# A change to a kernel

A Trainium2 kernel in Tile for eight cores. Each change is traced through the code before it is run; then its result is given, and at the end why.

## The inputs

From the reference program:

~~~python
kernel_name = 'mk_cond_resid_d2_seqx_r4_b4075b'
~~~

The reference program's inputs, by name, type and shape, before any split over the cores:

~~~text
x: bfloat16 [64, 64, 256]
cond_1024: bfloat16 [64, 256]
L0_cond_weight: bfloat16 [512, 512]
L0_cond_bias: bfloat16 [512]
L1_cond_gate_w: bfloat16 [768, 4]
L1_cond_gate_b: bfloat16 [4]
L1_cond_time_w: bfloat16 [256, 8]
L1_cond_time_b: bfloat16 [8]
L1_cond_ew1: bfloat16 [4, 256, 1024]
L1_cond_eb1: bfloat16 [4, 1024]
L1_cond_ew2: bfloat16 [4, 1024, 256]
L1_cond_eb2: bfloat16 [4, 256]
L1_cond_sw1: bfloat16 [256, 1024]
L1_cond_sb1: bfloat16 [1024]
L1_cond_sw2: bfloat16 [1024, 256]
L1_cond_sb2: bfloat16 [256]
~~~

## The kernel

This version passes the check below.

~~~python
import numpy as np
from contextlib import ExitStack
import concourse.bass as bass
from concourse import mybir
from concourse.libnrt import PhysicalAddress
from concourse.replica_groups import get_dma_mask_from_physical, logical_to_physical_core_id
BF = mybir.dt.bfloat16
F32 = mybir.dt.float32
ALU = mybir.AluOpType
ACT = mybir.ActivationFunctionType
ENG = mybir.EngineType
AX = mybir.AxisListType
TB = 8
T = 64
U = 256
E = 4
HEAD = 21
GROUPS = [(0, 6), (6, 13), (13, 21), (21, 28), (28, 35), (35, 42), (42, 50), (50, 57), (57, 64)]
COL = 0.513
WINDOW = 632.0
MM = 27.0
W1 = {4: 2, 0: 6, 1: 9, 3: 13, 2: 17}
W2 = {4: 4, 0: 8, 1: 11, 3: 15, 2: 19}
BLOCKS = [(0, 16), (16, 32), (32, 48), (48, 57), (57, 64)]
def live(g):
    t0, t1 = GROUPS[g]
    drop = (2,) if t1 <= HEAD else (1,) if t0 >= HEAD and t1 <= 2 * HEAD else ()
    return [e for e in (0, 1, 3, 2) if e not in drop]
def input_shard_spec():
    ax = ("core_a", "core_b", "hbm")
    return {"x": (ax, None, None), "cond_1024": (ax, None)}
def kernel(tc, ins, outs):
    nc = tc.nc
    out = outs[0]
    ng = len(GROUPS)
    with ExitStack() as es:
        cp = es.enter_context(tc.sbuf_pool(name="const", bufs=1))
        wk = es.enter_context(tc.sbuf_pool(name="work", bufs=2))
        x = ins["x"]
        xtok = cp.tile([128, 4, U], BF, name="xtok")
        w0 = cp.tile([128, 4, 512], BF, name="w0")
        w0d = ins["L0_cond_weight"][:, :].rearrange("(k p) n -> p k n", p=128)
        h0 = cp.tile([TB, U], BF, name="h0")
        brow = cp.tile([128, 512], BF, name="brow")
        rows = cp.tile([128, 128], BF, name="rows")
        def load_x(g, eng):
            eng.dma_start(out=xtok[:, g, :], in_=x[:, 16 * g:16 * g + 16, :].rearrange("b t u -> t b u"))
        nc.sync.dma_start(out=w0[:, 2:4, :], in_=w0d[:, 2:4, :])
        nc.scalar.dma_start(out=w0[:, 0:2, :], in_=w0d[:, 0:2, :])
        load_x(0, nc.sync)
        nc.scalar.dma_start(out=h0[:], in_=ins["cond_1024"][:, :])
        nc.vector.memset(brow[:], 0.0)
        nc.vector.memset(brow[0:1, 0:256], 1.0)
        nc.scalar.dma_start(out=brow[1:2, :], in_=ins["L0_cond_bias"][None, :])
        nc.scalar.preload_act_table_set("gelu_apprx_tanh_and_others")
        ident = cp.tile([128, 128], BF, name="ident")
        warm = cp.tile([128, 512], BF, name="warm")
        nc.gpsimd.memset(warm[:], 0.0)
        nc.gpsimd.memset(ident[:], 1.0)
        nc.gpsimd.affine_select(out=ident[:], in_=ident[:], compare_op=ALU.is_equal, fill=0.0, base=0,
                                pattern=[[-1, 128]], channel_multiplier=1)
        ones = cp.tile([128, 128], BF, name="ones")
        nc.gpsimd.memset(ones[:], 1.0)
        D0 = [[cp.tile([128, 8, 4], F32, name=f"d0_{q}{i}") for i in range(2)] for q in range(2)]
        for q in range(2):
            for i in range(2):
                nc.gpsimd.memset(D0[q][i][:, :, 0], 0.0)
                nc.gpsimd.memset(D0[q][i][:, :, 1], -1.0)
                nc.gpsimd.memset(D0[q][i][:, :, 3], 1.0)
        for g in range(1, 4):
            load_x(g, nc.sync)
        nc.vector.memset(rows[:], 0.0)
        w1 = [cp.tile([128, 2, 1024], BF, name=f"w1_{e}") for e in range(5)]
        w2 = [cp.tile([128, 8, U], BF, name=f"w2_{e}") for e in range(5)]
        for e in (4, 0, 1, 3, 2):
            a, b = (ins["L1_cond_sw1"][:, :], ins["L1_cond_sw2"][:, :]) if e == 4 else (ins["L1_cond_ew1"][e, :, :], ins["L1_cond_ew2"][e, :, :])
            nc.sync.dma_start(out=w1[e][:], in_=a.rearrange("(k p) n -> p k n", p=128))
            nc.sync.dma_start(out=w2[e][:], in_=b.rearrange("(k p) n -> p k n", p=128))
        rx = [cp.tile([64, u1 - u0, U], BF, name=f"rx{b}") for b, (u0, u1) in enumerate(BLOCKS)]
        nc.gpsimd.dma_start(out=rows[0:32, :], in_=ins["L1_cond_eb1"][:, :].rearrange("e (c p) -> (e c) p", p=128))
        nc.gpsimd.dma_start(out=rows[32:40, :], in_=ins["L1_cond_sb1"][:].rearrange("(c p) -> c p", p=128))
        nc.gpsimd.dma_start(out=rows[40:48, :], in_=ins["L1_cond_eb2"][:, :].rearrange("e (c p) -> (e c) p", p=128))
        nc.gpsimd.dma_start(out=rows[48:50, :], in_=ins["L1_cond_sb2"][:].rearrange("(c p) -> c p", p=128))
        gw = cp.tile([128, 6, E], BF, name="gw")
        nc.gpsimd.dma_start(out=gw[:], in_=ins["L1_cond_gate_w"][:, :].rearrange("(a p) e -> p a e", p=128))
        tw = cp.tile([128, 2, 8], BF, name="tw")
        nc.gpsimd.dma_start(out=tw[:], in_=ins["L1_cond_time_w"][:, :].rearrange("(k p) e -> p k e", p=128))
        gb = cp.tile([TB, 12], BF, name="gb")
        nc.gpsimd.dma_start(out=gb[:, 0:4], in_=ins["L1_cond_gate_b"][None, :].broadcast_to([TB, 4]))
        nc.gpsimd.dma_start(out=gb[:, 4:12], in_=ins["L1_cond_time_b"][None, :].broadcast_to([TB, 8]))
        GT = cp.tile([128, 4, 2, E], BF, name="GT")
        gs = cp.tile([128, 6, E], F32, name="gs")
        nc.gpsimd.tensor_scalar(out=gs[:, 0:2, :], in0=gw[:, 0:2, :], scalar1=1.0 / 64, scalar2=None, op0=ALU.mult)
        nc.gpsimd.tensor_scalar(out=gs[:, 2:6, :], in0=gw[:, 2:6, :], scalar1=1.0 / 43, scalar2=None, op0=ALU.mult)
        nc.gpsimd.tensor_tensor(out=GT[:, 0], in0=gs[:, 0:2, :], in1=gs[:, 2:4, :], op=ALU.add)
        nc.gpsimd.tensor_tensor(out=GT[:, 1], in0=gs[:, 0:2, :], in1=gs[:, 4:6, :], op=ALU.add)
        nc.gpsimd.tensor_tensor(out=gs[:, 0:2, :], in0=gs[:, 0:2, :], in1=gs[:, 2:4, :], op=ALU.add)
        nc.gpsimd.tensor_tensor(out=GT[:, 2], in0=gs[:, 0:2, :], in1=gs[:, 4:6, :], op=ALU.add)
        nc.gpsimd.tensor_scalar(out=GT[:, 3], in0=GT[:, 2], scalar1=0.5, scalar2=None, op0=ALU.mult)
        for b in range(len(BLOCKS)):
            nc.gpsimd.tensor_copy(rx[b][:, 0, 0:4], GT[0:64, 3, 0, :])
        xT = cp.tile([128, 2, T * TB], BF, name="xT")
        hT0 = cp.tile([128, 2, TB], BF, name="hT0")
        H0 = cp.tile([128, 2, TB], BF, name="H0")
        rowsT = cp.tile([128, 50], F32, name="rowsT")
        D1 = [cp.tile([128, 16, 4], F32, name=f"d1_{i}") for i in range(2)]
        hist = cp.tile([128, T, 16, 4], BF, name="hist")
        x1T = cp.tile([128, 2, T * TB], BF, name="x1T")
        base = cp.tile([128, 2, T * TB], BF, name="base")
        ysb = [cp.tile([128, 2, T * TB], BF, name=f"y{e}") for e in range(E)]
        prod = [cp.tile([128, 2, T * TB], BF, name=f"pr{e}") for e in range(E)]
        mine = [cp.tile([128, U], BF, name=f"mine{b}") for b in range(len(BLOCKS))]
        S = cp.tile([128, 5, 16], BF, name="S")
        nc.gpsimd.memset(prod[2][:, :, 0:HEAD * TB], 0.0)
        nc.gpsimd.memset(prod[1][:, :, HEAD * TB:2 * HEAD * TB], 0.0)
        pR = es.enter_context(tc.psum_pool(name="pR", bufs=1))
        R = [[pR.tile([128, T, TB], F32, name=f"R{j}{q}") for q in range(2)] for j in range(2)]
        banks = [pR.tile([128, 512], F32, name=f"bank{i}") for i in range(4)]
        idle = list(range(4))
        act_q, dve_q, pe_q, pre_q, l1_q, l2_q = [], [], [], [], [], []
        def take(shape):
            i = idle.pop(0)
            n = int(np.prod(shape))
            v = banks[i][:, 0:n]
            return i, v if len(shape) == 1 else v.rearrange("p (a b) -> p a b", a=shape[0])
        clock = [0]
        def xpose(g, cut):
            bk, p = take([2, 128])
            for k in range(2):
                nc.tensor.matmul(p[:, k, :], lhsT=xtok[:, g, k * 128:(k + 1) * 128], rhs=ident[:], start=True, stop=True)
            def copy(c0, c1):
                nc.vector.tensor_copy(xT[:, :, g * 128 + c0:g * 128 + c1], p[:, :, c0:c1])
                if c1 == 128:
                    idle.append(bk)
                    have[g] = clock[0]
            for c0, c1 in zip((0,) + cut, cut + (128,)):
                dve_q.append((200.0, lambda c0=c0, c1=c1: copy(c0, c1)))
        def pre(j, q, t0, t1, first):
            o = R[j][q][:, t0:t1, :]
            col = slice(j * 256 + q * 128, j * 256 + q * 128 + 128)
            res = []
            for i, (lhsT, rhs) in enumerate(((w0[:, 0, col], xT[:, 0, t0 * TB:t1 * TB]), (w0[:, 1, col], xT[:, 1, t0 * TB:t1 * TB]),
                                             (brow[:, col], ones[:, 0:(t1 - t0) * TB]))):
                res.append(((t1 - t0) * TB / 2.4 + 3, lambda: have.get(t0 // 16, 99) < clock[0],
                            lambda i=i, lhsT=lhsT, rhs=rhs: nc.tensor.matmul(o, lhsT=lhsT, rhs=rhs, start=first and i == 0, stop=False, skip_group_check=True)))
            return res
        have = {}
        always = lambda: True
        free = lambda: len(idle) > 0
        def keep_warm(n):
            for _ in range(n):
                nc.tensor.matmul(banks[idle[0]][:], lhsT=warm[:, 0:128], rhs=warm[:], start=True, stop=True)
        with tc.manual_schedule(engines={ENG.PE, ENG.DVE}):
            keep_warm(8)
            nc.vector.tensor_scalar(out=w0[:, 2:4, :], in0=w0[:, 2:4, :], scalar1=0.5, scalar2=None, op0=ALU.mult)
            xpose(0, (64,))
            hb0, p = take([2, TB])
            for k in range(2):
                nc.tensor.matmul(p[:, k, :], lhsT=h0[:, k * 128:(k + 1) * 128], rhs=ident[0:TB, 0:TB], start=True, stop=True)
            keep_warm(1)
            dve_q.pop(0)[1]()
            nc.vector.tensor_scalar(out=H0[:], in0=p, scalar1=2.0, scalar2=None, op0=ALU.mult)
            nc.vector.tensor_copy(D1[0][:, :, 1:3], p.rearrange("p k b -> p (k b)")[:, :, None].to_broadcast([128, 16, 2]))
            dve_q.append((80.0, lambda: (nc.vector.tensor_copy(hT0[:], p), idle.append(hb0))))
            hflat = hT0[:].rearrange("p k b -> p (k b)")
            for q in range(2):
                for j in range(2):
                    for _, _, go in pre(j, q, 0, 8, True):
                        go()
        def ffn(g):
            t0, t1 = GROUPS[g]
            s = slice(t0 * TB, t1 * TB)
            n = (t1 - t0) * TB
            cpb = 4
            mm = max(25.0, n * COL)
            blocks = [b for b, (u0, u1) in enumerate(BLOCKS) if u0 < t1 and t0 < u1]
            hs, p1, p2, done, last = {}, {}, {}, {}, {}
            by_dve = {}
            on_dve = lambda e, c: by_dve.get((e, c // cpb))
            def bias(e, c):
                def go():
                    if c % cpb == 0:
                        if tail:
                            by_dve[e, c // cpb] = not gate and not dve_q and clk["DVE"] < clk["PE"] + 300.0
                        else:
                            by_dve[e, c // cpb] = sum(i[0] for i in dve_q) < 190 and clock[0] < T - 2
                        p1[e] = take([cpb, n])
                    if c == 0:
                        hs[e] = wk.tile([128, 8, 104], BF, name="hs", bufs=4)
                        done[e] = []
                        last[e] = 0
                    if on_dve(e, c):
                        return 0.0
                    r0 = e * 8 + c
                    nc.tensor.matmul(p1[e][1][:, c % cpb:c % cpb + 2, :], lhsT=rows[:], rhs=ident[:, r0:r0 + 2, None].to_broadcast([128, 2, n]),
                                     start=(c % cpb == 0), stop=False, skip_group_check=True)
                return (2 * n * COL, lambda: c % cpb or (len(idle) > 1 and clock[0] >= W1[e]), go,
                        lambda: 0.0 if c % cpb else free_at.get(idle[0], 0.0) if len(idle) > 1 else None)
            def l1(e, c, k):
                def go():
                    nc.tensor.matmul(p1[e][1][:, c % cpb, :], lhsT=w1[e][:, k, c * 128:c * 128 + 128], rhs=x1T[:, k, s],
                                     start=(on_dve(e, c) and c % cpb == 0 and k == 0), stop=(k == 1), skip_group_check=True)
                    if c % cpb == cpb - 1 and k == 1:
                        bk, pt = p1[e]
                        o = hs[e][:, c + 1 - cpb:c + 1, 0:n]
                        def gelu(src, slot):
                            if slot == "l1":
                                idle.append(bk)
                                free_at[bk] = clk["ACT"] + 150.0
                            nc.scalar.activation(out=o, in_=src, func=ACT.Gelu_apprx_tanh)
                            done[e].append(clk["ACT"] + 174.0 if tail else 0.0)
                            last[e] = clock[0]
                        def add():
                            r0 = e * 8 + c + 1 - cpb
                            hb = wk.tile([128, cpb, 104], F32, name="hb", bufs=3)
                            idle.append(bk)
                            free_at[bk] = clk["DVE"] + 150.0
                            nc.vector.tensor_tensor(out=hb[:, :, 0:n], in0=pt, in1=rowsT[:, r0:r0 + cpb, None].to_broadcast([128, cpb, n]), op=ALU.add)
                            act_q.append((cpb * n / 1.2 + 52.0, lambda: gelu(hb[:, :, 0:n], "hb"), clock[0], 9999.0))
                        if on_dve(e, c):
                            dve_q.append((cpb * n / 0.96 + 65.0, add))
                        else:
                            act_q.append((cpb * n / 1.2 + 52.0, lambda: gelu(pt, "l1"), clock[0], off[0]))
                return (mm, always, go, lambda: 0.0)
            def l2(e, m, c):
                def ready():
                    return c > 0 or (clock[0] >= W2[e] and len(done.get(e, ())) == 8 // cpb and last[e] < clock[0] and (m == 1 or len(idle) > 0))
                def go():
                    if m == 0 and c == 0:
                        p2[e] = take([2, n])
                    bk, pt = p2[e]
                    nc.tensor.matmul(pt[:, m, :], lhsT=w2[e][:, c, m * 128:m * 128 + 128], rhs=hs[e][:, c, 0:n], start=(c == 0), stop=(c == 7))
                    if m == 1 and c == 7:
                        def evac():
                            idle.append(bk)
                            free_at[bk] = clk["DVE"] + 150.0
                            for b in blocks:
                                todo[b, e] -= 1
                                got[b, e] = clk["DVE"] + 128.0
                            if e == 4:
                                for k in range(2):
                                    nc.vector.scalar_tensor_tensor(out=base[:, k, s], in0=pt[:, k, :], scalar=rowsT[:, 48 + k:49 + k], in1=x1T[:, k, s],
                                                                   op0=ALU.add, op1=ALU.add)
                            else:
                                nc.vector.tensor_tensor(out=ysb[e][:, :, s], in0=pt, in1=rowsT[:, 40 + 2 * e:42 + 2 * e, None].to_broadcast([128, 2, n]), op=ALU.add)
                        dve_q.append(((2 * n if e == 4 else 2 * n) / 0.96 + (130.0 if e == 4 else 65.0), evac))
                def when():
                    if m == 0 and c == 0 and not idle or len(done.get(e, ())) <= c // cpb:
                        return None
                    return max(done[e][c // cpb], free_at.get(idle[0], 0.0) if m == 0 and c == 0 else 0.0)
                return (mm, ready, go, when)
            for e in [4] + live(g):
                for c0 in range(0, 8, cpb):
                    l1_q.extend(bias(e, c) for c in range(c0, c0 + cpb, 2))
                    l1_q.extend(l1(e, c, k) for c in range(c0, c0 + cpb) for k in range(2))
                l2_q.extend(l2(e, m, c) for m in range(2) for c in range(8))
        todo = {(b, e): sum(u0 < t1 and t0 < u1 and e in [4] + live(g) for g, (t0, t1) in enumerate(GROUPS))
                for b, (u0, u1) in enumerate(BLOCKS) for e in range(5)}
        off = [0.0]
        tail = []
        got = {}
        free_at = {}
        clk = {"PE": 250.0, "ACT": 250.0, "DVE": 250.0}
        def run_pe(budget):
            off[0] = 216.0
            while True:
                for src in (pe_q, l2_q, l1_q):
                    if src and budget >= 0.6 * src[0][0] and src[0][1]():
                        break
                else:
                    return budget
                cost, _, go = src.pop(0)[:3]
                if go() == 0.0:
                    continue
                off[0] += cost
                budget -= cost
        def run_act(until):
            at = 566.0
            while act_q:
                cost, go, step, ready = act_q[0]
                start = at if step < clock[0] else max(at, ready + 200.0)
                if start + cost > until:
                    break
                act_q.pop(0)
                go()
                at = start + cost
        def run_dve(at):
            while dve_q and at + dve_q[0][0] <= 1500.0:
                cost, go = dve_q.pop(0)
                go()
                at += cost
        def x1_of(g):
            s = slice(*GROUPS[g])
            for k in range(2):
                v = lambda a: a[:, k, GROUPS[g][0] * TB:GROUPS[g][1] * TB].rearrange("p (t b) -> p t b", b=TB)
                nc.vector.scalar_tensor_tensor(out=v(x1T), in0=hist[:, s, k * TB:(k + 1) * TB, 3], scalar=0.5, in1=v(xT), op0=ALU.mult, op1=ALU.add)
        def region_sum(i, a, t0, t1):
            with nc.allow_low_precision(reason="fp32 sums, rounded once as matmul operands"):
                nc.vector.reduce_sum(S[:, i, :].rearrange("p (k b) -> p k b", b=TB), a[:, :, t0 * TB:t1 * TB].rearrange("p k (t b) -> p k b t", b=TB), axis=AX.X)
        def last_sum():
            with nc.allow_low_precision(reason="fp32 sums, rounded once as matmul operands"):
                nc.vector.reduce_sum(S[:, 4, :], hist[:, 57:62, :, 3].rearrange("p t j -> p j t"), axis=AX.X)
        smod = cp.tile([TB, 8], F32, name="smod")
        silu = cp.tile([128, 2, TB], BF, name="silu")
        th = cp.tile([128, 16], F32, name="th")
        def mod_act():
            nc.scalar.activation(out=th[:], in_=hflat, func=ACT.Tanh, scale=0.5)
        def mod_dve():
            nc.vector.tensor_scalar(out=th[:], in0=th[:], scalar1=0.5, scalar2=0.5, op0=ALU.mult, op1=ALU.add)
            nc.vector.tensor_tensor(out=silu[:].rearrange("p k b -> p (k b)"), in0=th[:], in1=hflat, op=ALU.mult)
        pm = []
        def mod_pe():
            bk, pt = take([8])
            pm.append(pt[0:TB, :])
            for k in range(2):
                nc.tensor.matmul(pm[0], lhsT=silu[:, k, :], rhs=tw[:, k, :], start=(k == 0), stop=(k == 1))
            def fin():
                idle.append(bk)
                nc.vector.tensor_tensor(out=smod[:], in0=pm[0], in1=gb[:, 4:12], op=ALU.add)
            g2 = cp.tile([TB, 4], F32, name="g2")
            dve_q.append((80.0, fin))
            dve_q.append((200.0, lambda: nc.vector.tensor_scalar(out=smod[:, 0:4], in0=smod[:, 0:4], scalar1=1.0, scalar2=None, op0=ALU.add)))
            dve_q.append((200.0, lambda: nc.vector.tensor_tensor(out=g2[:], in0=smod[:, 0:4], in1=gb[:, 0:4], op=ALU.mult)))
            dve_q.append((200.0, lambda: nc.vector.tensor_tensor(out=smod[:, 4:8], in0=smod[:, 4:8], in1=g2[:], op=ALU.add)))
        def rows_pe():
            bk, pr = take([128])
            nc.tensor.matmul(pr, lhsT=rows[:], rhs=ident[:], start=True, stop=True)
            def fin():
                idle.append(bk)
                nc.vector.tensor_copy(rowsT[:], pr[:, 0:50])
            dve_q.append((110.0, fin))
        pz, pzb = [], []
        def gate_mm(r, k, lhsT, first=False, last=False):
            if not pz:
                pzb[:], pt = [idle[0]], take([E])[1]
                pz.append(pt[0:TB, :])
            nc.tensor.matmul(pz[0], lhsT=lhsT, rhs=GT[:, r, k, :], start=first, stop=last, skip_group_check=True)
        def gate_early():
            res = []
            for i, r in enumerate((0, 1, 2, 2, 3)):
                for k in range(2):
                    first = i == 0 and k == 0
                    res.append((MM, free if first else always, lambda r=r, k=k, i=i, first=first: gate_mm(r, k, S[:, i, k * TB:(k + 1) * TB], first=first)))
            return res
        def gate_late(t):
            for k in range(2):
                gate_mm(3, k, hist[:, t, k * TB:(k + 1) * TB, 3], last=(t == T - 1 and k == 1))
        gend = {t1: g for g, (t0, t1) in enumerate(GROUPS)}
        gend = {t1: g for g, (t0, t1) in enumerate(GROUPS)}
        with tc.manual_schedule(engines={ENG.PE, ENG.Activation, ENG.DVE}):
            for t in range(T):
                clock[0] = t
                par = t % 2
                for k in range(2):
                    rhs = H0[:, k, :] if t == 0 else hist[:, t - 1, k * TB:(k + 1) * TB, 3]
                    for q in range(2):
                        for j in range(2):
                            col = j * 256 + q * 128
                            nc.tensor.matmul(R[j][q][:, t, :], lhsT=w0[:, 2 + k, col:col + 128], rhs=rhs,
                                             start=False, stop=True, skip_group_check=True)
                for q in range(2):
                    nc.scalar.activation(out=D0[q][par][:, :, 2], in_=R[0][q][:, t, :], func=ACT.Tanh, scale=0.5)
                    nc.scalar.activation(out=D1[par][:, q * TB:(q + 1) * TB, 0:4:3].rearrange("p i j -> p j i"),
                                         in_=R[1][q][:, t, None, :].to_broadcast([128, 2, TB]), func=ACT.Tanh)
                for q in range(2):
                    nc.vector.tensor_tensor_scan(out=hist[:, t, q * TB:(q + 1) * TB, :].rearrange("p i j -> p (i j)"),
                                                 data0=D0[q][par][:].rearrange("p i j -> p (i j)"),
                                                 data1=D1[par][:, q * TB:(q + 1) * TB, :].rearrange("p i j -> p (i j)"),
                                                 initial=0.0, op0=ALU.mult, op1=ALU.add)
                if t == 0:
                    for g in range(4):
                        for q in range(2):
                            for j in range(2):
                                pre_q += pre(j, q, max(8, 16 * g), 16 * g + 16, False)
                if 1 <= t <= 3:
                    pe_q.append((110.0, free, lambda g=t: xpose(g, ())))
                if t == 1:
                    act_q.append((110.0, mod_act, 0, 0.0))
                if t == 2:
                    dve_q.append((150.0, mod_dve))
                if t == 40:
                    pe_q.insert(0, (2 * MM, free, mod_pe))
                if t == 3:
                    pe_q.append((56.0, free, rows_pe))
                for i, at, a, t0, t1 in ((0, 22, x1T, 0, 21), (1, 44, x1T, 21, 42), (3, 47, xT, 57, 64), (2, 57, x1T, 42, 57)):
                    if t == at:
                        dve_q.append((61.0 + 16 * (t1 - t0), lambda i=i, a=a, t0=t0, t1=t1: region_sum(i, a, t0, t1)))
                if t == 61:
                    dve_q.insert(0, (160.0, last_sum))
                if t == 62:
                    pe_q[0:0] = gate_early()
                if t == 63:
                    pe_q.insert(0, (2 * MM, always, lambda: gate_late(62)))
                npre = 0
                while npre < min(3, len(pre_q)) and pre_q[npre][1]():
                    npre += 1
                left = run_pe(WINDOW - 66.0 * npre)
                if left > 270 and t > 0 and idle:
                    keep_warm(2 if left > 530 else 1)
                for _ in range(npre):
                    pre_q.pop(0)[2]()
                a_load, d_load = sum(i[0] for i in act_q), sum(i[0] for i in dve_q) + (130.0 + 16 * (GROUPS[gend[t + 1]][1] - GROUPS[gend[t + 1]][0]) if t + 1 in gend else 0.0)
                by_act = t + 1 < T and d_load > 453.0 - 370.0 * (a_load <= 485.0) and d_load - 540.0 > a_load - 620.0
                run_act(1065.0 if by_act else 1195.0)
                at = 960.0
                if by_act:
                    nc.scalar.activation(out=D1[1 - par][:, :, 1:3], in_=hist[:, t, :, 3:4].to_broadcast([128, 16, 2]), func=ACT.Copy, scale=0.5)
                elif t + 1 < T:
                    nc.vector.tensor_scalar(out=D1[1 - par][:, :, 1:3], in0=hist[:, t, :, 3:4].to_broadcast([128, 16, 2]), scalar1=0.5, scalar2=None,
                                            op0=ALU.mult)
                    at = 1047.0
                if t + 1 in gend:
                    g = gend[t + 1]
                    x1_of(g)
                    at += 130.0 + 2 * TB * (GROUPS[g][1] - GROUPS[g][0])
                    ffn(g)
                run_dve(at)
        wv = cp.tile([128, E, TB], BF, name="wv")
        def gate_ops():
            V = nc.vector
            til = lambda n, sh: cp.tile(sh, F32, name=n)
            z, d, q, den, pr, rank = (til(n, [TB, E]) for n in ("z", "d", "q", "den", "pr", "rank"))
            m, s2, gt, both = til("m", [TB, 1]), til("s2", [TB, 1]), til("gt", [TB, E, E]), til("both", [TB, 2 * E])
            wd = cp.tile([TB, E, TB], BF, name="wd")
            res = []
            def op(name, deps, go, cost=73.0, eng="DVE"):
                res.append((name, deps, go, cost, eng))
            op("z", ["pz"], lambda: V.tensor_tensor(out=z[:], in0=pz[0], in1=smod[:, 0:4], op=ALU.mult))
            op("z2", ["z"], lambda: V.tensor_tensor(out=z[:], in0=z[:], in1=smod[:, 4:8], op=ALU.add))
            op("m", ["z2"], lambda: V.reduce_max(m[:], z[:], axis=AX.X))
            op("c0", ["z2"], lambda: V.tensor_tensor(out=gt[:, 0, :], in0=z[:], in1=z[:, 0:1].to_broadcast([TB, E]), op=ALU.is_gt))
            op("d", ["m"], lambda: V.tensor_scalar(out=d[:], in0=z[:], scalar1=m[:, 0:1], scalar2=None, op0=ALU.subtract), 131.0)
            op("q", ["d"], lambda: nc.scalar.activation(out=q[:], in_=d[:], func=ACT.Tanh, scale=0.5), 97.0, "ACT")
            for e in range(1, E):
                op("c", ["z2"], lambda e=e: V.tensor_tensor(out=gt[:, e, 0:e], in0=z[:, 0:e], in1=z[:, e:e + 1].to_broadcast([TB, e]), op=ALU.is_ge))
                op("c", ["z2"], lambda e=e: V.tensor_tensor(out=gt[:, e, e:E], in0=z[:, e:E], in1=z[:, e:e + 1].to_broadcast([TB, E - e]), op=ALU.is_gt))
            op("rank", ["c"], lambda: V.reduce_sum(rank[:], gt[:], axis=AX.X), 85.0)
            op("den", ["q"], lambda: V.tensor_scalar(out=den[:], in0=q[:], scalar1=-1.0, scalar2=1.0, op0=ALU.mult, op1=ALU.add))
            op("rec", ["den"], lambda: V.reciprocal(den[:], den[:]), 94.0)
            op("pr", ["rec"], lambda: V.scalar_tensor_tensor(out=pr[:], in0=q[:], scalar=1.0, in1=den[:], op0=ALU.add, op1=ALU.mult))
            op("both", ["pr", "rank"], lambda: V.scalar_tensor_tensor(out=both[:, 0:E], in0=rank[:], scalar=1.5, in1=pr[:], op0=ALU.is_lt, op1=ALU.mult))
            op("both2", ["pr"], lambda: V.tensor_scalar(out=both[:, E:2 * E], in0=pr[:], scalar1=1e-8, scalar2=None, op0=ALU.mult))
            op("s2", ["both", "both2"], lambda: V.reduce_sum(s2[:], both[:], axis=AX.X))
            op("rec2", ["s2"], lambda: V.reciprocal(s2[:], s2[:]))
            op("wd", ["rec2"], lambda: V.scalar_tensor_tensor(out=wd[:], in0=both[:, 0:E, None].to_broadcast([TB, E, TB]), scalar=s2[:, 0:1],
                                                              in1=ident[0:TB, None, 0:TB].to_broadcast([TB, E, TB]), op0=ALU.mult, op1=ALU.mult), 163.0)
            pw = banks[pzb[0]][:, 0:E * TB].rearrange("p (e b) -> p e b", e=E)
            op("pw", ["wd"], lambda: nc.tensor.matmul(pw, lhsT=ones[0:TB, 0:128], rhs=wd[:], start=True, stop=True), 125.0, "PE")
            def spread():
                V.tensor_copy(wv[:], pw)
                idle.append(pzb[0])
                free_at[pzb[0]] = clk["DVE"] + 150.0
            op("wv", ["pw"], spread, 98.0)
            return res
        regions = {0: [(0, 512)], 1: [(0, 168), (336, 512)], 2: [(168, 512)], 3: [(0, 512)]}
        nb = len(BLOCKS)
        made = {}
        def product(b, e):
            for lo, hi in regions[e]:
                lo, hi = max(lo, BLOCKS[b][0] * TB), min(hi, BLOCKS[b][1] * TB)
                if lo < hi:
                    nt = (hi - lo) // TB
                    v = lambda a: a[:, :, lo:hi].rearrange("p k (t b) -> p k t b", b=TB)
                    nc.vector.tensor_tensor(out=v(prod[e]), in0=v(ysb[e]), in1=wv[:, e, None, None, :].to_broadcast([128, 2, nt, TB]), op=ALU.mult)
        def combine(b, i):
            c0, c1 = BLOCKS[b][0] * TB, BLOCKS[b][1] * TB
            if b not in po:
                po[b] = take([U])
            bk, pt = po[b]
            a = base if i == 4 else prod[i]
            added[b].append(i)
            for k in range(2):
                nc.tensor.matmul(pt[0:c1 - c0, k * 128:(k + 1) * 128], lhsT=a[:, k, c0:c1], rhs=ident[:],
                                 start=(len(added[b]) == 1 and k == 0), stop=(len(added[b]) == 5), skip_group_check=True)
            if len(added[b]) == 5:
                def copy():
                    nc.scalar.copy(mine[b][0:c1 - c0, :], pt[0:c1 - c0, :])
                    idle.append(bk)
                    free_at[bk] = clk["ACT"] + 150.0
                act_q.insert(0, (264.0, copy))
        po, added = {}, {b: [] for b in range(nb)}
        with tc.manual_schedule(engines={ENG.PE, ENG.Activation, ENG.DVE}):
            gate_late(T - 1)
            gate = gate_ops()
            tail.append(True)
            ends = {"pz": 386.0 + 70.0}
            lat = {"PE": 200.0, "ACT": 150.0, "DVE": 128.0}
            queues = {"ACT": [(i, 0.0) for i in act_q], "DVE": [(i, 0.0) for i in dve_q]}
            act_q.clear()
            dve_q.clear()
            def run(eng, start, cost, go):
                clk[eng] = start + cost
                go()
                for name, q in (("ACT", act_q), ("DVE", dve_q)):
                    queues[name] += [(i, clk[eng] + lat[eng]) for i in q]
                    q.clear()
            while True:
                best = []
                for k, (name, deps, go, cost, eng) in enumerate(gate):
                    if any(g[4] == eng for g in gate[:k]):
                        continue
                    if all(x in ends for x in deps) and not any(x == g[0] for g in gate for x in deps):
                        best.append((max([clk[eng]] + [ends[x] for x in deps]), -1, eng, cost, go, ("gate", k)))
                hold = min([i[0] for i in best if i[2] == "DVE"], default=1e9)
                for eng in ("ACT", "DVE"):
                    if queues[eng]:
                        (item, at) = queues[eng][0]
                        start = max(clk[eng], at)
                        if eng == "ACT" or start + item[0] < hold + 60.0:
                            best.append((start, 0, eng, item[0], item[1], ("queue", eng)))
                if not gate:
                    for b in range(nb):
                        if (b, 4) not in made and todo[b, 4] == 0:
                            made[b, 4] = got.get((b, 4), 0.0) + 50.0
                    ready = [(b, e) for b in range(nb) for e in range(E) if todo[b, e] == 0 and (b, e) not in made]
                    if ready:
                        b, e = ready[0]
                        n = (BLOCKS[b][1] - BLOCKS[b][0]) * TB
                        best.append((max(clk["DVE"], got.get((b, e), 0.0), ends["wv"]), 1, "DVE", 70.0 + n * 1.04, lambda b=b, e=e: product(b, e), ("made", (b, e))))
                    nxt = min((b for b in range(nb) if len(added[b]) < 5), default=nb)
                    if nxt < nb and (added[nxt] or idle):
                        terms = [(made[nxt, e], e) for e in range(5) if (nxt, e) in made and e not in added[nxt]]
                        if terms:
                            at, e = min(terms)
                            best.append((max(clk["PE"], at + 50.0, 0.0 if added[nxt] else free_at.get(idle[0], 0.0)), 0, "PE", 132.0, lambda e=e: combine(nxt, e), None))
                for r, q in ((1, l2_q), (2, l1_q)):
                    if q and q[0][3]() is not None:
                        best.append((max(clk["PE"], q[0][3]()), r, "PE", q[0][0], q[0][2], ("pe", q)))
                if not best:
                    break
                start, _, eng, cost, go, kind = min(best, key=lambda i: i[:2])
                if kind and kind[0] == "pe":
                    kind[1].pop(0)
                if kind and kind[0] == "queue":
                    queues[eng].pop(0)
                if kind and kind[0] == "made":
                    made[kind[1]] = start + cost + 128.0
                old = clk[eng]
                run(eng, start, cost, lambda: (None if go() != 0.0 else clk.__setitem__(eng, old)))
                if kind and kind[0] == "gate":
                    ends[gate[kind[1]][0]] = clk[eng] + lat[eng]
                    del gate[kind[1]]
        with tc.collective(replica_groups=[list(range(8))], shared_outs=[r[:] for r in rx], sems=nb) as cc:
            for arm in tc.SwitchCoreId([ENG.Pool, ENG.SP], n=128):
                rank = arm.logical % 8
                root = PhysicalAddress.from_phys(logical_to_physical_core_id(arm.logical - rank))
                spread = lambda phys: [i for i in range(16) if get_dma_mask_from_physical(phys, root.phys) >> i & 1]
                if rank:
                    engines = spread(arm.pa.phys)
                    for b, (u0, u1) in enumerate(BLOCKS):
                        cc.remote_dma_fused([bass.RemoteDMATransfer(
                            pieces=[([bass.Src(mine[b][8 * t:8 * t + 8, :])],
                                     [bass.Dst(rx[b][8 * rank:8 * rank + 8, t, :], rid=arm.pa.rid, pnc=root.pnc, write_sem=cc.sems[b].sem)])
                                    for t in range(j, u1 - u0, len(engines))], dma_engine_mask=1 << i) for j, i in enumerate(engines) if j < u1 - u0])
                else:
                    cc.wait_entry_barrier(synchronizes=[r[:] for r in rx])
                    for b, (u0, u1) in enumerate(BLOCKS):
                        n = sum(min(u1 - u0, len(spread(logical_to_physical_core_id(arm.logical + r)))) for r in range(1, 8))
                        cc.wait_inc(cc.sems[b], n, acquire=[rx[b][:]])
                    with tc.manual_schedule(engines={ENG.SP}):
                        for b, (u0, u1) in enumerate(BLOCKS):
                            nc.sync.dma_start(out=out[0:8, u0:u1, :].rearrange("b t u -> t b u"), in_=mine[b][0:(u1 - u0) * TB, :])
                            nc.sync.dma_start(out=out[8:64, u0:u1, :], in_=rx[b][8:64, :, :])
~~~

## The check

Each version is built for the chip and then run in the instruction-level simulator with its race detector on. The run must end, and the outputs must be finite and agree with the reference within bounds. A version can fail by a data race, a semaphore race, a deadlock, NaN or inf, wrong values, a read of memory that it has not written, or a refusal by the build. The simulator fills memory that was never written with NaN and refuses most reads of bytes that still belong to an earlier tile. Tile gives a tile its slot at its first write; tiles of one tag take their slots in the order in which the code first writes them, while other ready work may be reordered; a deadlock over slots is found when the kernel is built. The race detector takes semaphore waits and drains, with what follows from them, as order. Queue order serves between TensorE's matmuls and transposes, except in the row-tile case below; on another engine it does not order a compute instruction's write after an earlier compute instruction's read, whatever the distance. It also counts as data races, when nothing orders them, two engines on one PSUM bank and 32-partition quadrant, reads included; two matmuls from different row tiles of one tiling mode into one bank and quadrant; and two Pool instructions in which different Q7 cores both read or both write the same 16 partitions, the cores being counted from each operand's start partition. A wait on an engine's compute instruction covers its earlier compute instructions. Most reads of SBUF or PSUM bytes last written under another tensor's name are refused, padding included.

## Change 1, to the kernel above

~~~diff
--- before.py
+++ after.py
@@ -181,12 +181,12 @@
                 def go():
                     if c % cpb == 0:
                         if tail:
-                            by_dve[e, c // cpb] = not gate and not dve_q and clk["DVE"] < clk["PE"] + 300.0
+                            by_dve[e, c // cpb] = not gate and len(l1_q) > 20 and clk["DVE"] < clk["PE"] + 300.0
                         else:
                             by_dve[e, c // cpb] = sum(i[0] for i in dve_q) < 190 and clock[0] < T - 2
                         p1[e] = take([cpb, n])
                     if c == 0:
-                        hs[e] = wk.tile([128, 8, 104], BF, name="hs", bufs=4)
+                        hs[e] = wk.tile([128, 8, 104], BF, name="hs", bufs=10)
                         done[e] = []
                         last[e] = 0
                     if on_dve(e, c):
@@ -523,7 +523,7 @@
                         if terms:
                             at, e = min(terms)
                             best.append((max(clk["PE"], at + 50.0, 0.0 if added[nxt] else free_at.get(idle[0], 0.0)), 0, "PE", 132.0, lambda e=e: combine(nxt, e), None))
-                for r, q in ((1, l2_q), (2, l1_q)):
+                for r, q in ((2, l2_q), (1, l1_q)):
                     if q and q[0][3]() is not None:
                         best.append((max(clk["PE"], q[0][3]()), r, "PE", q[0][0], q[0][2], ("pe", q)))
                 if not best:
~~~

### Trace

1. The diff, in order.
   - Hunk 1, `by_dve` under `tail`: `not dve_q` becomes `len(l1_q) > 20`. It chooses between bias by PE matmul and bias by a DVE add into `hb` (tag `hb`, 3 slots).
   - Hunk 1, `hs`: 4 slots become 10, each 8·104·2 = 1664 B.
   - Hunk 2: after the time loop, ranks swap, so `l1_q` beats `l2_q` when their starts tie. This moves PE order, the `idle` list of four banks, and how many `hs` tiles live at once.

2. Space: six more slots add 9984 B per partition. The large tiles are `w1`+`w2` 40960, `rx` 32768, `hist` 8192, `ysb`+`prod` 16384, `hs` 16640 and `hb` 4992. With the rest, the sum is near 141 KB. The Trainium skill's SBUF page gives about 208 KiB usable. It fits.

3. Does the new test split one expert between paths? Per chunk `l1_q` holds 2 biases and 8 matmuls, so 20 entries per expert. The entry is popped before `go()`. Last expert: 19 left at c=0 and 9 at c=4, both false. The one before: 39 and 29, both true. The boundary falls between experts.

4. Why that matters: `done[e]` is a list that does not tell the chunks apart, and of the gelus `when()` for l2 asks only `len(done.get(e, ())) <= c // cpb`. If chunk 0 went by DVE and chunk 1 by ACT, the gelu of chunk 1 could be emitted first and l2 would read `hs` chunk 0 before its write. Can the clock clause cause it? At `go()`, `clk["PE"]` is already start+57. A DVE item chosen earlier started no later than that start and costs at most 298 (n=56, 4·56/0.96+65), a product 203. So `clk["DVE"] < clk["PE"] + 300.0` stays true once `gate` is empty, for groups 7 and 8. `not gate` only turns true, giving ACT then DVE, where the first gelu already stands ahead in the ACT list. No new split arises.

5. An expert straddling the loop's end, with chunk 0's add left in `dve_q` and chunk 1 on ACT, is a remaining case. At t=63, `at` becomes 1202 and 298.3 overruns 1500, so an add finished there would be left over. The state entering the tail is untouched by the diff, since all edits to choices are under `tail`. Whether such an add exists needs the full schedule by hand. The new rank only makes l2 later where both compete, though it can bring chunk 1 forward. This stays a small doubt.

6. Path of the last expert: bias with `start=(c % cpb == 0)` clears the bank's bits, the second bias overwrites its columns, and l1 has start False and adds. On the DVE path the first l1 matmul starts the bank and later columns find clear bits. Both agree with the PSUM rule.

7. Can banks starve? l1 opens a chunk only with `len(idle) > 1`, so it leaves one. Combine opens one block at a time (`nxt`). Worst case: two l1 banks, one combine, one l2. The l1 banks return through gelu or add, which need no further bank; l2 returns through `evac`. Combine waiting on a product therefore never holds the last obstacle. During the gate `pz` holds one bank, three remain, and combine is off. The loop does not break with work left.

8. `hs` slots: can gelu of tile N wait on l2 of tile N−10 placed later on PE? l2 is FIFO in the same expert order, so this requires more than ten unfinished experts at the loop's end. Group 8 brings 5. One expert costs PE 32·28.7 = 919 plus up to 230 of bias. Work through group 7 is roughly 32–40 µs, near 35 with about half the chunks on DVE; capacity is about 33 µs after prefetch and the `W1` waits. The backlog is two or three experts, so about eight live tiles, under ten. With the old four slots and this order it would have been tight; the raise covers it.

9. `hb` slots: a fourth add waits for the first gelu. A gelu costs 239 against 298 per add, so ACT keeps pace, and that gelu depends on its own add, a free `hs` slot and the ACT instructions ahead of it. Likely no cycle closes.

10. Bank reuse between engines goes through the `banks` tiles, whose accesses Tile orders. `free_at` is only a time estimate.

11. Weighing: no new operand form appears. The riskiest new access is l2 reading `hs` after the reordered l1 burst, closed by `len(done.get(e, ())) <= c // cpb` as long as no expert goes DVE then ACT, and by `bufs=10` for slots. The residual risk is step 5 or a larger backlog. The forecast is a pass.

Verdict before the run: it passes the check (chance of passing: 85 in 100).

### Result

The version passed the check.

## Why change 1 passed

A near version deadlocked:

~~~text
concourse.bass_interp.DeadlockException: Deadlock detected!
Tile hs_2667 (needed by I-2686, InstActivation from kernel.py::210) is waiting for a slot of tag 'hs' (without tag= or offset=, a tile's tag is its name) of pool 'work' (bufs=4); all of that tag's slots are held by hs_2536, hs_2581, hs_2613, hs_2640.
If the tiles on a line above must be live at the same time, raise bufs= for their tag or give some of them another tag.
Core 0, ins I-2698, InstMatmult from kernel.py::473 deadlocked waiting for instruction I-2686, InstActivation from kernel.py::210 to complete in instruction I-2698
[cut]
~~~

From that version to this one:

~~~diff
--- before.py
+++ after.py
@@ -187,5 +187,5 @@
                         p1[e] = take([cpb, n])
                     if c == 0:
-                        hs[e] = wk.tile([128, 8, 104], BF, name="hs", bufs=4)
+                        hs[e] = wk.tile([128, 8, 104], BF, name="hs", bufs=10)
                         done[e] = []
                         last[e] = 0
~~~

The easiest place to break is the `hs` slot count after `((2, l2_q), (1, l1_q))` lets first-layer work win ties. A tile written by a gelu holds its slot until the last second-layer matmul of its expert has read it, and those matmuls now come later on PE. `bufs=10` keeps this right.

The near version differs only in `bufs=4`. Its message shows hs_2536, hs_2581, hs_2613 and hs_2640 holding all four slots while gelu I-2686 needs a fifth tile, hs_2667. I-2698, a matmul on PE, waits for I-2686. Counted from the hunk headers, it is the matmul in `combine`, likely reusing a bank through the gelu's `idle.append(bk)`. The holders' remaining reads, likely second-layer matmuls placed behind I-2698, cannot run, so no slot is freed.

The rule comes from the code and the message: inside `tc.manual_schedule(engines={ENG.PE, ENG.Activation, ENG.DVE})`, where PE issues in the written order, that order must release a slot before any matmul that depends on a gelu still needing one. With ten slots hs_2667 gets one. In the kernel before the change four sufficed with `((1, l2_q), (2, l1_q))`, which drains second-layer work first on ties; its `by_dve` test differs as well, so the runs shown do not separate the two edits. Tile finds the cycle while building, so nothing reached a chip.

The trace in hindsight. The forecast was right. Step 8 decided it: it named the gelu waiting on later PE work and closed it with the ten slots.

Step 8 is false in "it would have been tight": four slots with this order deadlock, a fifth tile being needed. Its "about eight live tiles" and its backlog of two or three experts were guesses; the result shows only that ten suffice.

Step 7 is false in "Worst case: two l1 banks": `len(idle) > 1` admits an opening at four, three and two idle banks, so three l1 banks can be held with one left. Its "one combine" is too low as well: a finished block keeps its bank until `copy`, when `nxt` has already moved on. Its conclusion survives, since gelu, add and `copy` return those banks.

Step 4 is false in "A DVE item chosen earlier started no later than that start": an l1 opening is no candidate while `len(idle) > 1` fails, so a DVE item with a later start can be chosen first, and the clock clause is not guaranteed to stay true. The pass shows only that no harmful split occurred.

The pass settles step 5's doubt for the simulator: no add left over from the loop let l2 read unwritten `hs`.

To carry over. When a change moves producers ahead of consumers on one in-order engine, count how many tiles of the shared tag are live until their last read, and check that no instruction ahead of those reads depends on a writer still waiting for a slot.
